# A change to a kernel

A Trainium2 kernel in raw Bass. Each change is traced through the code before it is run; then its result is given, and at the end why.

## The inputs

From the reference program:

~~~python
kernel_name = 'mk_adaln_ffn_d2_seqx_r4_a8d453'
~~~

The reference program's inputs, by name, type and shape:

~~~text
x: float32 [16, 256, 256]
cond_1024: float32 [16, 256]
L0_cond_router_W: float32 [512, 8]
L0_cond_router_bias: float32 [8]
L0_cond_w1: float32 [256, 512]
L0_cond_w3: float32 [256, 512]
L0_cond_w2: float32 [512, 256]
L0_cond_W1e: float32 [8, 256, 256]
L0_cond_W2e: float32 [8, 256, 256]
L0_ffn_gamma: float32 [256]
L0_ffn_beta: float32 [256]
L0_ffn_w_q: float32 [2048, 256]
L0_ffn_keys: float32 [8, 64, 2, 128]
L0_ffn_key_in: float32 [4096, 256]
L0_ffn_key_out: float32 [4096, 256]
L1_cond_Wx: float32 [256, 1024]
L1_cond_Wh: float32 [256, 1024]
L1_cond_b: float32 [1024]
L1_ffn_ln1_g: float32 [256]
L1_ffn_ln1_b: float32 [256]
L1_ffn_w_qkv: float32 [256, 768]
L1_ffn_b_qkv: float32 [768]
L1_ffn_w_o: float32 [256, 256]
L1_ffn_b_o: float32 [256]
L1_ffn_ln2_g: float32 [256]
L1_ffn_ln2_b: float32 [256]
L1_ffn_gate_w: float32 [256, 8]
L1_ffn_gate_b: float32 [8]
L1_ffn_W1: float32 [8, 256, 1024]
L1_ffn_b1: float32 [8, 1024]
L1_ffn_W2: float32 [8, 1024, 256]
L1_ffn_b2: float32 [8, 256]
~~~

## The kernel

This version passes the check below. Parts that the changes do not touch are left out, as marked.

~~~python
import concourse.bass as bass
from concourse import mybir
from contextlib import ExitStack
NB, T, D = 16, 256, 256
N = NB * T
class Program:
    def __init__(self, nc, ctx):
        self.nc, self.ctx = nc, ctx
        self.q = {k: [] for k in ("tensor", "vector", "scalar", "gpsimd", "sync")}
        self.sem = {k: ctx.enter_context(nc.semaphore("s_" + k)) for k in self.q}
        self.count = {k: 0 for k in self.q}
        self.seen = {k: {} for k in self.q}
# ... lines 13 to 15 left out
    def wait(self, eng, after):
        for tok in after:
            if tok is None:
                continue
            sem, v = tok
            if self.seen[eng].get(id(sem), 0) < v:
                self.seen[eng][id(sem)] = v
                self.q[eng].append(lambda e, sem=sem, v=v: e.wait_ge(sem, v))
    def op(self, eng, f, *after, sig=True):
        self.wait(eng, after)
        if not sig:
            self.q[eng].append(f)
            return None
        self.count[eng] += 1
        s = self.sem[eng]
        self.q[eng].append(lambda e: f(e).then_inc(s, 1))
        return (s, self.count[eng])
    def new_sem(self, name):
        s = self.ctx.enter_context(self.nc.semaphore(name))
        self.dma_count[id(s)] = 0
        self.dsems.append(s)
        return s
    def dma(self, eng, out, in_, sem, *after):
        self.wait(eng, after)
        self.dma_count[id(sem)] += 16
        self.q[eng].append(lambda e: e.dma_start(out, in_).then_inc(sem, 16))
        return (sem, self.dma_count[id(sem)])
# ... lines 43 to 52 left out
        self.t, self.words, self.at = t, words, 0
    def take(self, *dims, dt=None):
        n = 1
        for d in dims:
            n *= d
        half = dt is not None and mybir.dt.size(dt) == 2
        w = (n + 1) // 2 if half else n
        w = (w + 7) // 8 * 8
        v = self.t[:, self.at:self.at + w]
        self.at += w
        assert self.at <= self.words, (self.at, self.words)
        if dt is not None:
            v = v.bitcast(dt)
        v = v[:, 0:n]
        if len(dims) == 2:
            v = v.rearrange("p (a b) -> p a b", a=dims[0])
        elif len(dims) == 3:
            v = v.rearrange("p (a b c) -> p a b c", a=dims[0], b=dims[1])
        elif len(dims) == 4:
            v = v.rearrange("p (a b c d) -> p a b c d", a=dims[0], b=dims[1], c=dims[2])
        return v
def build(nc, I, out, dbg=None):
    f32, f16, u32 = mybir.dt.float32, mybir.dt.float16, mybir.dt.uint32
    ALU, ACT, AX = mybir.AluOpType, mybir.ActivationFunctionType, mybir.AxisListType
    WORDS = 53200
    ctx = ExitStack()
    with ctx:
        P = Program(nc, ctx)
        arena = Arena(ctx.enter_context(nc.sbuf_tensor("arena", [128, WORDS], f32)), WORDS)
        ps = ctx.enter_context(nc.psum_tensor("ps", [128, 4096], f32))
        x1d = nc.dram_tensor("x1_scratch", [T, NB, D], f32, kind="Internal").ap()
        x2d = nc.dram_tensor("x2_scratch", [32, 128, D], f32, kind="Internal").ap()
        xsd = nc.dram_tensor("xs_scratch", [9216, D], f32, kind="Internal").ap()
        ysd = nc.dram_tensor("ys_scratch", [9216, D], f32, kind="Internal").ap()
        op, dma = P.op, P.dma
        take = arena.take
        def take_at(at, *dims, dt=None):
            keep, arena.at = arena.at, at
            v = take(*dims, dt=dt)
            arena.at = keep
            return v
        def bank(b, n=1):
            return ps[:, 512 * b:512 * (b + n)]
        free = [()] * 8
        def mm(o, l, r, start, stop, *after, sig=False):
            return op("tensor", lambda e: e.matmul(o, l, r, start=start, stop=stop), *after, sig=sig)
        def tr(o, i, *after, sig=False):
            return op("tensor", lambda e: e.transpose(o, i, ident), *after, sig=sig)
        def act(o, i, fn, *after, bias=0.0, scale=1.0, acc=None):
            if acc is None:
                return op("scalar", lambda e: e.activation(o, i, fn, bias=bias, scale=scale), *after)
            return op("scalar", lambda e: e.activation(o, i, fn, bias=bias, scale=scale, accum_out=acc), *after)
        def tt(o, a, b, alu, *after):
            return op("vector", lambda e: e.tensor_tensor(o, a, b, alu), *after)
        def ts(o, a, s1, s2, o0, o1, *after):
            if o1 is None:
                return op("vector", lambda e: e.tensor_scalar(o, a, s1, None, o0), *after)
            return op("vector", lambda e: e.tensor_scalar(o, a, s1, s2, o0, o1), *after)
        def stt(o, a, s, b, o0, o1, *after):
            return op("vector", lambda e: e.scalar_tensor_tensor(o, a, s, b, o0, o1), *after)
        def cp(o, i, *after):
            return op("vector", lambda e: e.tensor_copy(o, i), *after)
        def red(o, i, alu, *after, neg=False):
            return op("vector", lambda e: e.tensor_reduce(o, i, AX.X, alu, negate=neg), *after)
        def mx8(o, i, *after):
            return op("vector", lambda e: e.max(o, i), *after)
        def ix8(o, m, v, *after):
            return op("vector", lambda e: e.max_index(o, m, v), *after)
        def recip(o, i, *after):
            return op("vector", lambda e: e.reciprocal(o, i), *after)
        def load(tile, name, *after, eng="sync"):
            s = P.new_sem("l_" + name)
            return dma(eng, tile, I[name], s, *after)
        def barrier():
            toks = [(P.sem[k], P.count[k]) for k in P.q if P.count[k]]
            for k in P.q:
                P.wait(k, toks)
        ident = take(128)
        t_id = load(ident, "ident")
        iota8 = take(8)
        t_i8 = load(iota8, "iota8")
# ... lines 134 to 270 stand in the diff
        ba = take(2)
        gb = [load(ga, "gamma"), load(ba, "beta")]
        mv = take(2, 2)
        t = cp(mv, mv0, t)
        a_, b_ = take(2), take(2)
        t = act(a_, mv[:, :, 1], ACT.Sqrt, t, t_eps, bias=epst)
        t = recip(a_, a_, t)
        t = tt(a_, a_, ga, ALU.mult, t, *gb)
        t = tt(b_, mv[:, :, 0], a_, ALU.mult, t)
        t_ab = tt(b_, ba, b_, ALU.subtract, t)
        if dbg:
            s = P.new_sem("dbg0")
            dma("sync", dbg["xcT"], xcT, s)
        if dbg and dbg.get('upto') == 1:
            return finish()
        bf16 = mybir.dt.bfloat16
        Kc = take(2, 1024)
        Wx = take(2, 1024)
        W3 = take(3, 2, 1024, dt=bf16)
        lb = take(8)
        h0 = take(2, 16)
        mark = arena.at
        wq, kT, Wh = take(16, 256), take(16, 64), take(2, 1024)
        wr_ = take(2, 1024)
        t_k = [load(wq, "wq"), load(kT, "keysT")]
        t_wx = [load(Wx, "Wx"), load(Wh, "Wh"), load(lb, "lb"), load(h0, "h0T")]
        for c in range(2):
            for g in range(16):
                b = 2 * c + g // 8
                t = mm(bank(b)[:, 64 * (g % 8):64 * (g % 8) + 64], wq[:, g, 128 * c:128 * c + 128], kT[:, g, :],
                       True, True, *t_k, sig=(g % 8 == 7))
                if g % 8 == 7:
                    t_Kc = cp(Kc[:, c, 512 * (g // 8):512 * (g // 8) + 512], bank(b), t)
        t = ts(Wx[:, :, 768:1024], Wx[:, :, 768:1024], 2.0, None, ALU.mult, None, *t_wx)
        t = ts(lb[:, 6:8], lb[:, 6:8], 2.0, None, ALU.mult, None, t)
        t = ts(Wh[:, :, 0:768], Wh[:, :, 0:768], 0.5, None, ALU.mult, None, t)
        t = cp(W3[:, 0], Wh, t)
        t = tt(wr_, Wh, W3[:, 0], ALU.subtract, t)
        t = cp(W3[:, 1], wr_, t)
        t_W3 = tt(W3[:, 2], wr_, W3[:, 1], ALU.subtract, t)
        t_h0 = ts(h0, h0, 2.0, None, ALU.mult, None, t)
        barrier()
        arena.at = mark
# ... lines 314 to 318 left out
        X = take(128, 64, dt=f16)
# ... lines 320 to 338 left out
        s_xr = [P.new_sem(f"xr{i}") for i in range(2)]
        s_x1 = [P.new_sem(f"x1{i}") for i in range(2)]
        t_c = op("vector", lambda e: e.memset(cst, 0.0))
        barrier()
        free = [()] * 8
        V = {"X_read": None, "G": [None] * 16, "out": [None] * 16, "xW": [None, None], "xW_read": [None, None],
# ... lines 345 to 365 left out
        def topk(blk):
# ... lines 367 to 371 left out
            for g in range(16):
                t2 = ix8(I8[:, g, :], S8[:, g, :], ps[:, 64 * g:64 * g + 64], t1)
# ... lines 374 to 384 left out
            t2 = t1
# ... lines 386 to 395 left out
            io = iota8.unsqueeze(1).to_broadcast([128, 64, 8])
# ... lines 397 to 407 left out
            t2 = red(ss, es, ALU.add, t_es)
            t2 = recip(ss, ss, t2)
            t2 = tt(es, es, ss.unsqueeze(2).to_broadcast([128, 8, 8]), ALU.mult, t2)
            V["Z"] = cp(Z[:, 2], dup(es.rearrange("p a b -> p (a b)")), t2)
        def ztrans():
            for i in range(3):
                t = tr(bank(0)[:, 128 * i:128 * i + 128], Z[:, i].rearrange("p a b -> p (a b)"), V["Z"], *free[0],
                       sig=(i == 2))
# ... lines 416 to 420 left out
            for i in range(4):
                t2 = ts(xh16[:, i], R3[:, 0], -32.0 * i, None, ALU.add, None, t1)
            t2 = cp(xl16, R3[:, 1], t1)
            t2 = cp(wv[:, 0], R3[:, 2], t1)
            V["sp"] = tt(wv[:, 1], R3[:, 2], wv[:, 0], ALU.subtract, t2)
        def xbuild():
            for i in range(4):
                t3 = tt(X[:, 32 * i:32 * i + 32, :], iot, xh16[:, i].unsqueeze(1).to_broadcast([128, 32, 64]),
                        ALU.is_equal, V["sp"], t_iot, V["X_read"])
                yield 1
            t3 = tt(Y12[:, 1], iot, xl16.unsqueeze(1).to_broadcast([128, 32, 64]), ALU.is_equal, V["sp"])
            yield 1
            for i in range(2):
                t3 = tt(Y12[:, i], Y12[:, 1], wv[:, i].unsqueeze(1).to_broadcast([128, 32, 64]), ALU.mult, t3)
# ... lines 435 to 449 left out
        def outmm(jp):
            for j in (2 * jp, 2 * jp + 1):
                t = mm(bank(7)[:, 0:256], G[:, j, :], kout[:, j, :], j == 0, j == 31, V["A"], t_kout, *free[7],
                       sig=(j % 2 == 1))
# ... lines 454 to 482 left out
        def split_h(src, n, after):
# ... lines 484 to 486 left out
            t2 = cp(h3[:, n, :, 1], hr, t)
# ... lines 488 to 581 left out
        for t_ in range(8 * NBLK - 16, 8 * NBLK - 8):
# ... lines 583 to 587 left out
        for t_ in range(8 * NBLK - 8, 8 * NBLK):
# ... lines 589 to 591 left out
        if dbg:
            dma("sync", dbg["hT"], xcT, P.new_sem("dbg1"))
        if dbg and dbg.get('upto') == 3:
            return finish()
        arena.at = after_a
        hall = take(32, 256)
# ... lines 598 to 605 left out
        t_g = [load(gw, "gate_w"), load(gb_, "gate_b")]
        lgt = take(32, 8)
        stt6, mv1, rstd = take(32, 6), take(32, 2), take(32)
        free = [()] * 8
        hT = xcT.rearrange("p c (t b) -> p c t b", b=16)
        for m in range(32):
            q, thf = m // 2, m % 2
            b = m % 4
            for c in range(2):
                t = tr(bank(b)[:, 128 * c:128 * c + 128], hT[:, c, 128 * thf:128 * thf + 128, q], *free[b],
                       sig=(c == 1))
# ... lines 617 to 623 left out
        arena_m = arena.at
# ... lines 625 to 629 left out
        NP = 4
# ... lines 631 to 635 left out
        on, oT = take(2, 256), take(2, 256)
# ... lines 637 to 639 left out
        s_i = [P.new_sem(f"xi{i}") for i in range(NXB)]
        s_o = [P.new_sem(f"xo{i}") for i in range(NXB)]
        t_xo = [None] * NXB
        free = [()] * 8
        R = {k: None for k in ("xh", "h1T", "kT", "on", "oT", "h2")}
# ... lines 645 to 687 left out
        def post(sq):
# ... lines 689 to 711 left out
            t_x = []
# ... lines 713 to 715 left out
            for j in range(2):
# ... lines 717 to 721 left out
                t2 = op("vector", lambda e, m=m: e.bn_stats(stt6[:, m], hall[:, m]), t1)
                t3 = tt(xb[x], xb[x], hall[:, m], ALU.add, t1, t_x[j])
# ... lines 724 to 729 left out
            for m in (2 * sq, 2 * sq + 1):
                t2 = ts(hall[:, m], hall[:, m], mv1[:, m, 0:1], rstd[:, m:m + 1], ALU.subtract, ALU.mult, t1)
# ... lines 732 to 752 left out
        t_e, t_pt, t_tr, t_pv = {}, {}, {}, {}
        def scores(n):
# ... lines 755 to 762 left out
            for hh in range(2):
                t2 = act(Pp[n % NP][:, hh], bank(b)[:, 256 * hh:256 * hh + 256], ACT.Exp, t1, t_tr.get(n - NP),
# ... lines 765 to 770 left out
        def transposes(n):
            b = 4 + n % 2
            for a in range(4):
                t = tr(bank(b)[:, 128 * a:128 * a + 128], Pp[n % NP][:, a // 2, 128 * (a % 2):128 * (a % 2) + 128], t_e[n],
                       *free[b], sig=(a == 3))
            t_tr[n] = t
            t_pt[n] = cp(PT[n % NP], bank(b).rearrange("p (a b) -> p a b", a=4), t, t_pv.get(n - NP))
            free[b] = (t_pt[n],)
        def values(n):
            sq, qb, p_ = n // 16, n // 8 % 2, n % 8
            i = sq % 2
            for a in range(4):
                h, kb = 2 * p_ + a // 2, a % 2
                t = mm(bank(6 + i)[:, 256 * qb + 16 * h:256 * qb + 16 * h + 16], PT[n % NP][:, a],
                       vv[i][:, kb, 16 * h:16 * h + 16], kb == 0, kb == 1, t_pt[n], Q["v"][i], *free[6 + i], sig=(a == 3))
# ... lines 786 to 788 left out
        for _ in pre(0):
# ... lines 790 to 792 left out
        for n in range(NU + 3):
            if n < NU:
                if n % 16 == 0:
                    for _ in gp:
                        pass
                    gp = pre(n // 16 + 1) if n // 16 < 15 else iter(())
                scores(n)
            if 2 <= n < NU + 2:
                transposes(n - 2)
            if n >= 3:
                values(n - 3)
                if (n - 3) % 16 == 15:
                    for _ in gq:
                        pass
                    gq = post((n - 3) // 16)
            next(gp, None)
            next(gq, None)
        for _ in gq:
            pass
        t_lg = Q["lg"]
        t_x2 = list(t_xo)
        for k in P.q:
            P.wait(k, t_x2)
# ... lines 816 to 822 stand in the diff
            t_w1 = dma("sync", Wr1[:, e], I["W1"][:, e].rearrange("p a b -> p (a b)"), s_w[0])
# ... lines 824 to 834 stand in the diff
        o1, o2, oo = take(32, 8), take(32, 8), take(32, 8)
        dd = take(32)
        cum, tot, pre_ = take(32, 8), take(32, 8), take(32, 8)
        cnt8, cntu, nb8, end8 = take(8), take(8, dt=u32), take(8), take(8)
        cmp_ = take(72, 8)
        sf = take(2, 32)
        eidf = take(72)
        assert arena.at <= after_a
        free = [()] * 8
        t = t_lg
        for m in range(32):
            t1 = mx8(mm8[:, m], lgt[:, m], t)
        for m in range(32):
            t2 = ix8(ii8[:, m], mm8[:, m], lgt[:, m], t1)
        t = cp(ii8f, ii8, t2)
# ... lines 850 to 897 stand in the diff
        arena.at = base
        Wb1, Wb2 = [take(2, 1024) for _ in range(2)], [take(8, 256) for _ in range(2)]
        assert arena.at <= after_a
        arena.at = after_a
        NX = 4
        xs = [take(256) for _ in range(NX)]
        hb = [take(2, 128) for _ in range(2)]
        hid = [take(8, 128) for _ in range(2)]
        yb = [take(256) for _ in range(NX)]
        bb1 = [take(8) for _ in range(2)]
        b2r = take(8, 256)
        assert arena.at <= after_a + 8192
        t_b2 = load(b2r, "b2")
        s_xs = [P.new_sem(f"xs{i}") for i in range(NX)]
        s_y = [P.new_sem(f"y{i}") for i in range(NX)]
        free = [()] * 8
        E = {"xs": {}, "xsr": [None] * NX, "w1": {}, "w2": {}, "w1r": [None, None], "w2r": [None, None], "br": [(), ()],
             "hb": {}, "hbr": [None, None], "hid": {}, "hidr": [None, None], "y": [None] * NX}
        def xs_load(n):
            E["xs"][n] = dma("sync", xs[n % NX], xsd[128 * n:128 * n + 128, :], s_xs[n % NX], E["xsr"][n % NX], t_sc)
        reg = {}
        def copy1(n):
            i = n % 2
            def first(e):
# ... lines 922 to 928 stand in the diff
                r = e.value_load(eid[0:1, n:n + 1], min_val=0, max_val=7)
                return e.activation(Wb2[i].rearrange("p a b -> p (a b)").unsqueeze(1), Wr2[:, bass.ds(r, 1)], ACT.Copy)
            E["w2"][n] = op("scalar", second, t_w2, t_eid, E["w2r"][i])
        def head(n):
            i = n % 2
            for c in range(2):
                t = tr(bank(i)[:, 128 * c:128 * c + 128], xs[n % NX][:, 128 * c:128 * c + 128], E["xs"][n], *free[i],
                       sig=(c == 1))
            E["xsr"][n % NX] = t
            for c in range(2):
                E["hb"][n] = act(hb[i][:, c], bank(i)[:, 128 * c:128 * c + 128], ACT.Identity, t, E["hbr"][i],
                                 bias=lnp[:, 3, c:c + 1], scale=lnp[:, 2, c:c + 1])
            free[i] = (E["hb"][n],)
        def up(n):
            i = n % 2
            for f in range(8):
                b = 2 + 2 * i + f // 4
                o = bank(b)[:, 128 * (f % 4):128 * (f % 4) + 128]
                for k in range(2):
                    t = mm(o, Wb1[i][:, k, 128 * f:128 * f + 128], hb[i][:, k], k == 0, k == 1, E["w1"][n], E["hb"][n],
                           *free[b], sig=(k == 1))
                if f == 3:
                    for g in range(4):
                        t1 = ts(hid[i][:, g], bank(b)[:, 128 * g:128 * g + 128], bb1[i][:, g:g + 1], 0.0, ALU.add, ALU.max,
                                t, E["hidr"][i])
                    free[b] = (t1,)
                if f == 7:
                    for g in range(4):
                        t2 = act(hid[i][:, 4 + g], bank(b)[:, 128 * g:128 * g + 128], ACT.Relu, t, E["hidr"][i], E["w1"][n],
                                 bias=bb1[i][:, 4 + g:5 + g])
                    free[b] = (t2,)
            E["w1r"][i] = E["hbr"][i] = t
            E["br"][i] = (t1, t2)
            E["hid"][n] = (t1, t2)
        def down(n):
            i = n % 2
            o = bank(6 + i)[:, 0:256]
            for f in range(8):
                t = mm(o, hid[i][:, f], Wb2[i][:, f], f == 0, f == 7, *E["hid"][n], E["w2"][n], *free[6 + i], sig=(f == 7))
            E["w2r"][i] = E["hidr"][i] = t
            t = op("vector", lambda e: e.tensor_tensor(yb[n % NX].unsqueeze(1), o.unsqueeze(1), b2r[:, bass.ds(reg[n], 1)],
                                                       ALU.add), t, t_b2, E["y"][n % NX])
            free[6 + i] = (t,)
            E["y"][n % NX] = dma("sync", ysd[128 * n:128 * n + 128, :], yb[n % NX], s_y[n % NX], t)
        for n in range(3):
            xs_load(n)
        copy1(0)
        head(0)
        for n in range(NBK + 1):
            if n < NBK:
                if n + 1 < NBK:
                    head(n + 1)
                    copy1(n + 1)
                copy2(n)
                up(n)
            if n:
                down(n - 1)
# ... lines 986 to 1013 stand in the diff
    def kp(a, k):
        return np.ascontiguousarray(a.reshape(k, 128, *a.shape[1:]).swapaxes(0, 1))
    def rep(a):
        return np.ascontiguousarray(np.broadcast_to(a.reshape(1, -1), (128, a.size)))
    x = i["x"]
    cond = i["cond_1024"]
    cT = kp(np.ascontiguousarray(cond.T), 2)
    d = {
        "xT": kp(np.ascontiguousarray(x.transpose(2, 1, 0)).reshape(256, N), 2),
        "xtb": np.ascontiguousarray(x.transpose(1, 0, 2)).reshape(32, 128, 256),
        "condT": np.ascontiguousarray(np.tile(cT, (1, 1, 8))),
        "h0T": cT,
        "rW": kp(i["L0_cond_router_W"], 4),
        "rb": rep(i["L0_cond_router_bias"]),
        "w1": kp(i["L0_cond_w1"], 2), "w3": kp(i["L0_cond_w3"], 2), "w2": kp(i["L0_cond_w2"], 4),
        "W1e": np.ascontiguousarray(i["L0_cond_W1e"].reshape(8, 2, 128, 256).transpose(2, 0, 1, 3)),
        "W2e": np.ascontiguousarray(i["L0_cond_W2e"].reshape(8, 2, 128, 256).transpose(2, 0, 1, 3)),
        "gamma": np.ascontiguousarray(i["L0_ffn_gamma"].reshape(2, 128).T),
        "beta": np.ascontiguousarray(i["L0_ffn_beta"].reshape(2, 128).T),
        "wq": kp(i["L0_ffn_w_q"], 16),
# ... lines 1034 to 1046 left out
        "b1": np.ascontiguousarray(i["L1_ffn_b1"].reshape(8, 8, 128).transpose(2, 0, 1)),
# ... lines 1048 to 1050 left out
        "tri": np.triu(np.ones((128, 128), np.float32), 1),
        "iota72": np.tile(np.arange(72, dtype=np.float32), (128, 1)),
        "iota8": np.tile(np.arange(8, dtype=np.float32), (128, 1)),
# ... lines 1054 to 1071 left out
~~~

## The check

Each version is built for the chip and then run in the instruction-level simulator with its race detector on. The run must end, and the outputs must be finite and agree with the reference within bounds. A version can fail by a data race, a semaphore race, a deadlock, NaN or inf, wrong values, a read of memory that it has not written, or a refusal by the build. The simulator fills memory that was never written with NaN and refuses most reads of bytes that still belong to an earlier tile.

## Change 1, to the kernel above

~~~diff
--- before.py
+++ after.py
@@ -134,137 +134,268 @@
         epst = take(1)
         t_eps = op("vector", lambda e: e.memset(epst, 1e-5))
         base = arena.at
-        zt = take_at(WORDS - 2304, 2304)
-        t_z = op("gpsimd", lambda e: e.memset(zt, 0.0))
-        s_z = P.new_sem("zero")
-        for i in range(8):
-            t_zero = dma("scalar", xsd.rearrange("(p n) d -> p (n d)", p=128)[:, 2304 * i:2304 * i + 2304], zt, s_z, t_z)
         def finish():
             P.wait("sync", [(v, P.dma_count[id(v)]) for v in P.dsems])
             P.emit(ctx.enter_context(nc.Block()))
+        NBK = 72
+        tri, ones, i72 = take(128), take(128), take(72)
+        slot, g12, eid = take(2, 32, dt=u32), take(2, 32), take(72, dt=u32)
+        base = arena.at
         xcT = take(2, N)
         after_a = arena.at
-        xT = [take(2, 512) for _ in range(2)]
-        s_xT = [P.new_sem(f"xT{i}") for i in range(2)]
+        xT, xtok, sh = take(2, N), take(32, 256), take(32, 256)
+        zt = take_at(after_a + 16384, 2304)
+        t_z = op("gpsimd", lambda e: e.memset(zt, 0.0))
+        w1, w3, w2 = take(2, 512), take(2, 512), take(4, 256)
+        we_at = arena.at
+        W1e, W2e = take(8, 512), take(8, 512)
+        silu_s, hs = take(512), take(4, 512)
+        scratch = arena.at
+        arena.at = base
         cT, rW, rb = take(2, 128), take(4, 8), take(8)
+        TL = take(8)
+        sg, sl, m8, i8f = take(32, 8), take(32, 8), take(32, 8), take(32, 8)
+        i8 = take(32, 8, dt=u32)
+        o1, o2, oo = take(32, 8), take(32, 8), take(32, 8)
+        cum, tot, pre_ = take(32, 8), take(32, 8), take(32, 8)
+        cnt8, cntu, nb8, end8 = take(8), take(8, dt=u32), take(8), take(8)
+        cmp_ = take(72, 8)
+        sf, eidf = take(2, 32), take(72)
+        dn, fl, rr = take(32), take(32), take(32)
+        assert arena.at <= after_a
+        arena.at = scratch
         t_r = [load(cT, "condT"), load(rW, "rW"), load(rb, "rb")]
-        w1, w3, w2 = take(2, 512), take(2, 512), take(4, 256)
-        t_xT = {}
-        def load_x(s, *after):
-            t_xT[s] = dma("sync", xT[s % 2], I["xT"][:, :, 512 * s:512 * (s + 1)], s_xT[s % 2], *after)
-        load_x(0)
-        t_w = [load(w1, "w1"), load(w3, "w3"), load(w2, "w2")]
-        W1e, W2e = take(8, 2, 256), take(8, 2, 256)
-        t_e = [load(W1e, "W1e"), load(W2e, "W2e")]
-        load_x(1)
-        TL = take(8)
-        comb = take(4, 8)
-        sg, sl, m8, oh = take(4, 8), take(4, 8), take(4, 8), take(2, 4, 8)
-        i8 = take(4, 8, dt=u32)
-        i8f, sel, dn, fl, rr = take(4, 8), take(2, 4, 8), take(4), take(4), take(4)
-        sv = take(2, 4)
-        silu_s, hs = take(512), take(4, 512)
-        he = [take(2, 512) for _ in range(2)]
-        acc = take(4, 256)
-        st = take(2, 8, 6)
-        for k in range(2):
-            t = mm(bank(0)[:, 0:8], cT[:, k, :], rW[:, 2 + k, :], k == 0, k == 1, *t_r, sig=(k == 1))
-        t_TL = cp(TL, bank(0)[:, 0:8], t)
-        free[0] = (t_TL,)
-        t_acc_read = None
-        t_he = [(), ()]
-        t_hs_read = None
-        t_bn = None
-        for s in range(8):
-            x_ = xT[s % 2]
-            for j in range(4):
+        s_xT = [P.new_sem(f"xT{i}") for i in range(8)]
+        t_xT = [dma("sync", xT[:, :, 512 * i:512 * i + 512], I["xT"][:, :, 512 * i:512 * i + 512], s_xT[i])
+                for i in range(8)]
+        t_w = [load(w1, "w1", t_xT[1]), load(w3, "w3"), load(w2, "w2")]
+        t_tri = [load(tri, "tri"), load(i72, "iota72")]
+        s_z = P.new_sem("zero")
+        for i in range(8):
+            t_zero = dma("sync", xsd.rearrange("(p n) d -> p (n d)", p=128)[:, 2304 * i:2304 * i + 2304], zt, s_z, t_z,
+                         t_xT[7])
+        t_tok = dma("sync", xtok, I["xtb"].rearrange("m p d -> p m d"), P.new_sem("xtok"), t_z)
+        t_e = [dma("sync", w.rearrange("p e (a b) -> p e a b", a=2), I[n_], P.new_sem(n_), t_tok)
+               for n_, w in (("W1e", W1e), ("W2e", W2e))]
+        t_one = op("vector", lambda e: e.memset(ones, 1.0))
+        def assign(o1, o2, oo, cum, tot, pre_, cnt8, cntu, nb8, end8, cmp_, sf, eidf, t):
+            t_oo = tt(oo, o1, o2, ALU.add, t)
+            oof = oo.rearrange("p a b -> p (a b)")
+            t = mm(bank(6)[:, 0:256], tri, oof, True, True, t_oo, *t_tri, *free[6], sig=True)
+            t3 = mm(bank(7)[:, 0:256], ones, oof, True, True, t_oo, t_one, *free[7], sig=True)
+            t_cum = cp(cum, bank(6)[:, 0:256].rearrange("p (a b) -> p a b", b=8), t)
+            t_tot = cp(tot, bank(7)[:, 0:256].rearrange("p (a b) -> p a b", b=8), t3)
+            free[6], free[7] = (t_cum,), (t_tot,)
+            for e in range(8):
+                t = op("vector", lambda v, e=e: v.tensor_tensor_scan(pre_[:, :, e], ones[:, 0:32], tot[:, :, e], 0.0,
+                                                                     ALU.mult, ALU.add), t_tot, t_one)
+            t = ts(cnt8, pre_[:, 31, :], 127.0, None, ALU.add, None, t)
+            t = cp(cntu, cnt8, t)
+            t = ts(cntu, cntu, 7, None, ALU.logical_shift_right, None, t)
+            t = cp(nb8, cntu, t)
+            t_end = op("vector", lambda v: v.tensor_tensor_scan(end8, ones[:, 0:8], nb8, 0.0, ALU.mult, ALU.add), t)
+            t = tt(nb8, end8, nb8, ALU.subtract, t_end)
+            t = ts(nb8, nb8, 128.0, None, ALU.mult, None, t)
+            t = tt(pre_, pre_, tot, ALU.subtract, t)
+            t = tt(cum, cum, pre_, ALU.add, t)
+            t = tt(cum, cum, nb8.unsqueeze(1).to_broadcast([128, 32, 8]), ALU.add, t)
+            for i, o_ in enumerate((o1, o2)):
+                t2 = tt(pre_, cum, o_, ALU.mult, t)
+                t = red(sf[:, i], pre_, ALU.add, t2)
+            t_slot = cp(slot, sf, t)
+            t = tt(cmp_, end8.unsqueeze(1).to_broadcast([128, 72, 8]), i72.unsqueeze(2).to_broadcast([128, 72, 8]),
+                   ALU.is_le, t_slot)
+            t = red(eidf, cmp_, ALU.add, t)
+            t = ts(eidf, eidf, 7.0, None, ALU.min, None, t)
+            return t_slot, cp(eid, eidf, t)
+        def scatter(name, src, *after):
+            s_sc = P.new_sem(name)
+            P.wait("gpsimd", after)
+            for m in range(32):
                 for k in range(2):
-                    t = mm(bank(0)[:, 8 * j:8 * j + 8], x_[:, k, 128 * j:128 * j + 128], rW[:, k, :], k == 0, k == 1,
-                           t_xT[s], *free[0], sig=(j == 3 and k == 1))
-            lg = bank(0)[:, 0:32].rearrange("p (a b) -> p a b", a=4)
-            t = tt(sl, lg, TL.unsqueeze(1).to_broadcast([128, 4, 8]), ALU.add, t, t_TL)
-            free[0] = (t,)
-            t_s = act(sg, sl, ACT.Sigmoid, t)
-            t = tt(sl, sg, rb.unsqueeze(1).to_broadcast([128, 4, 8]), ALU.add, t_s)
-            for j in range(4):
-                t1 = mx8(m8[:, j, :], sl[:, j, :], t)
-            for j in range(4):
-                t1 = ix8(i8[:, j, :], m8[:, j, :], sl[:, j, :], t1)
-            t = cp(i8f, i8, t1)
-            io = iota8.unsqueeze(1).to_broadcast([128, 4, 8])
+                    P.dma_count[id(s_sc)] += 16
+                    P.q["gpsimd"].append(lambda e, m=m, k=k: e.indirect_dma_start(
+                        xsd, bass.IndirectOffsetOnAxis(ap=slot[:, k, m:m + 1], axis=0), src[:, m], None)
+                        .then_inc(s_sc, 16))
+            return (s_sc, P.dma_count[id(s_sc)])
+        def gather(dst, m, sem, *after):
+            P.wait("gpsimd", after)
             for k in range(2):
-                t1 = tt(oh[:, k], i8f[:, :, k:k + 1].to_broadcast([128, 4, 8]), io, ALU.is_equal, t, t_i8)
-                t1 = tt(sel[:, k], oh[:, k], sg, ALU.mult, t1)
-                t1 = red(sv[:, k], sel[:, k], ALU.add, t1)
-            t = tt(dn, sv[:, 0], sv[:, 1], ALU.add, t1)
-            t = ts(fl, dn, 1e-9, None, ALU.is_gt, None, t)
-            t = ts(rr, dn, 1e-9, None, ALU.add, None, t)
-            t = recip(rr, rr, t)
-            t = tt(rr, rr, fl, ALU.mult, t)
-            t = ts(fl, fl, -0.5, 0.5, ALU.mult, ALU.add, t)
-            rrb = rr.unsqueeze(2).to_broadcast([128, 4, 8])
-            flb = fl.unsqueeze(2).to_broadcast([128, 4, 8])
-            t = tt(sel[:, 0], sel[:, 0], sel[:, 1], ALU.add, t)
-            t = tt(sel[:, 0], sel[:, 0], rrb, ALU.mult, t)
-            t = tt(oh[:, 0], oh[:, 0], oh[:, 1], ALU.add, t)
-            t = tt(oh[:, 0], oh[:, 0], flb, ALU.mult, t)
-            t_comb = tt(comb, oh[:, 0], sel[:, 0], ALU.add, t)
+                P.dma_count[id(sem)] += 16
+                P.q["gpsimd"].append(lambda e, k=k: e.indirect_dma_start(
+                    dst[:, k], None, ysd, bass.IndirectOffsetOnAxis(ap=slot[:, k, m:m + 1], axis=0)).then_inc(sem, 16))
+            return (sem, P.dma_count[id(sem)])
+        F = {"hs": None, "w2": None}
+        t_sh = {}
+        def shared(s):
+            x_ = xT[:, :, 512 * s:512 * s + 512]
             for c in range(4):
-                for w, b in ((w1, 2), (w3, 3)):
+                u = 2 * (c % 2)
+                for w, b in ((w1, u), (w3, u + 1)):
                     for k in range(2):
                         t = mm(bank(b), w[:, k, 128 * c:128 * c + 128], x_[:, k, :], k == 0, k == 1, t_xT[s],
                                *t_w, *free[b], sig=(k == 1))
-                    if b == 2:
+                    if b == u:
                         t_u = t
-                t_si = act(silu_s, bank(2), ACT.Silu, t_u, t_hs_read)
-                t_hs = tt(hs[:, c, :], silu_s, bank(3), ALU.mult, t_si, t)
-                t_hs_read = t_hs
-                free[2], free[3] = (t_si,), (t_hs,)
+                t_si = act(silu_s, bank(u), ACT.Silu, t_u, F["hs"])
+                F["hs"] = t_hs = tt(hs[:, c, :], silu_s, bank(u + 1), ALU.mult, t_si, t, F["w2"])
+                free[u], free[u + 1] = (t_si,), (t_hs,)
             for j in range(4):
+                b = 4 + j // 2
                 for c in range(4):
-                    t = mm(bank(4 + j // 2)[:, 256 * (j % 2):256 * (j % 2) + 256], hs[:, c, 128 * j:128 * j + 128],
-                           w2[:, c, :], c == 0, c == 3, t_hs, *free[4 + j // 2], sig=(c == 3))
+                    t = mm(bank(b)[:, 256 * (j % 2):256 * (j % 2) + 256], hs[:, c, 128 * j:128 * j + 128],
+                           w2[:, c, :], c == 0, c == 3, t_hs, *free[b], sig=(c == 3))
                 if j % 2:
-                    b = 4 + j // 2
-                    t_acc = act(acc[:, j - 1:j + 1, :], bank(b).rearrange("p (a b) -> p a b", a=2), ACT.Copy, t,
-                                t_acc_read)
-                    free[b] = (t_acc,)
-            for e in range(8):
-                h_ = he[e % 2]
-                for c in range(2):
-                    b = 2 + c
-                    for k in range(2):
-                        t = mm(bank(b), W1e[:, e, k, 128 * c:128 * c + 128], x_[:, k, :], k == 0, k == 1, t_e[0],
-                               *free[b], sig=(k == 1))
-                    t_h = act(h_[:, c, :], bank(b), ACT.Gelu, t, *t_he[e % 2])
-                    free[b] = (t_h,)
+                    t_sh[s] = act(sh[:, 4 * s + j - 1:4 * s + j + 1, :], bank(b).rearrange("p (a b) -> p a b", a=2),
+                                  ACT.Copy, t, t_zero)
+                    free[b] = (t_sh[s],)
+            F["w2"] = t
+        shared(0)
+        for k in range(2):
+            t = mm(bank(7)[:, 0:8], cT[:, k, :], rW[:, 2 + k, :], k == 0, k == 1, *t_r, sig=(k == 1))
+        t_TL = cp(TL, bank(7)[:, 0:8], t)
+        free[7] = (t_TL,)
+        for m in range(32):
+            for k in range(2):
+                t = mm(bank(6)[:, 8 * m:8 * m + 8], xT[:, k, 128 * m:128 * m + 128], rW[:, k, :], k == 0, k == 1,
+                       t_xT[m // 4], sig=(m == 31 and k == 1))
+        lg = bank(6)[:, 0:256].rearrange("p (a b) -> p a b", a=32)
+        t = tt(sl, lg, TL.unsqueeze(1).to_broadcast([128, 32, 8]), ALU.add, t, t_TL)
+        free[6] = (t,)
+        t_s = act(sg, sl, ACT.Sigmoid, t)
+        shared(1)
+        t = tt(sl, sg, rb.unsqueeze(1).to_broadcast([128, 32, 8]), ALU.add, t_s)
+        for j in range(32):
+            t1 = mx8(m8[:, j, :], sl[:, j, :], t)
+        for j in range(32):
+            t1 = ix8(i8[:, j, :], m8[:, j, :], sl[:, j, :], t1)
+        t = cp(i8f, i8, t1)
+        io = iota8.unsqueeze(1).to_broadcast([128, 32, 8])
+        for k, o_ in enumerate((o1, o2)):
+            t1 = tt(o_, i8f[:, :, k:k + 1].to_broadcast([128, 32, 8]), io, ALU.is_equal, t, t_i8)
+            t1 = tt(oo, o_, sg, ALU.mult, t1)
+            t1 = red(g12[:, k], oo, ALU.add, t1)
+        t_sv = t1
+        t_slot, t_eid = assign(o1, o2, oo, cum, tot, pre_, cnt8, cntu, nb8, end8, cmp_, sf, eidf, t_sv)
+        t = tt(dn, g12[:, 0], g12[:, 1], ALU.add, t_eid)
+        t = ts(fl, dn, 1e-9, None, ALU.is_gt, None, t)
+        t = ts(rr, dn, 1e-9, None, ALU.add, None, t)
+        t = recip(rr, rr, t)
+        t = tt(rr, rr, fl, ALU.mult, t)
+        t = ts(fl, fl, -0.5, 0.5, ALU.mult, ALU.add, t)
+        t = tt(g12, g12, rr.unsqueeze(1).to_broadcast([128, 2, 32]), ALU.mult, t)
+        t_g12 = tt(g12, g12, fl.unsqueeze(1).to_broadcast([128, 2, 32]), ALU.add, t)
+        t_sc = scatter("scatter0", xtok, t_slot, t_zero, t_tok)
+        for s in range(2, 5):
+            shared(s)
+        NX = 8
+        Wa1, Wa2 = [take(2, 256) for _ in range(2)], [take(2, 256) for _ in range(2)]
+        xs = [sh[:, 20 + i] for i in range(NX)]
+        hb, hid = [take(2, 128) for _ in range(2)], [take(2, 128) for _ in range(2)]
+        yb = [take(256) for _ in range(4)]
+        s_xs = [P.new_sem(f"axs{i}") for i in range(NX)]
+        s_y = [P.new_sem(f"ay{i}") for i in range(4)]
+        A = {"xs": {}, "xsr": [None] * NX, "w1": {}, "w2": {}, "w1r": [None, None], "w2r": [None, None],
+             "hb": {}, "hbr": [None, None], "hid": {}, "hidr": [None, None], "y": [None] * 4}
+        def a_load(n):
+            A["xs"][n] = dma("sync", xs[n % NX], xsd[128 * n:128 * n + 128, :], s_xs[n % NX], A["xsr"][n % NX], t_sc)
+        def a_head(n):
+            i = n % 2
+            for c in range(2):
+                t = tr(bank(i)[:, 128 * c:128 * c + 128], xs[n % NX][:, 128 * c:128 * c + 128], A["xs"][n], t_id,
+                       *free[i], sig=(c == 1))
+            A["xsr"][n % NX] = t
+            A["hb"][n] = act(hb[i], bank(i)[:, 0:256].rearrange("p (a b) -> p a b", a=2), ACT.Copy, t, A["hbr"][i])
+            free[i] = (A["hb"][n],)
+        a_reg = {}
+        def a_copy1(n):
+            i = n % 2
+            def first(e):
+                a_reg[n] = e.value_load(eid[0:1, n:n + 1], min_val=0, max_val=7)
+                return e.tensor_copy(Wa1[i].rearrange("p a b -> p (a b)").unsqueeze(1), W1e[:, bass.ds(a_reg[n], 1)])
+            A["w1"][n] = op("vector", first, t_eid, *t_e, A["w1r"][i])
+        def a_copy2(n):
+            i = n % 2
+            A["w2"][n] = op("vector", lambda e: e.tensor_copy(Wa2[i].rearrange("p a b -> p (a b)").unsqueeze(1),
+                                                              W2e[:, bass.ds(a_reg[n], 1)]), A["w2r"][i])
+        def a_up(n):
+            i = n % 2
+            for c in range(2):
+                for k in range(2):
+                    t = mm(bank(2 + i)[:, 128 * c:128 * c + 128], Wa1[i][:, k, 128 * c:128 * c + 128], hb[i][:, k],
+                           k == 0, k == 1, A["w1"][n], A["hb"][n], *free[2 + i], sig=(c == 1 and k == 1))
+            A["w1r"][i] = A["hbr"][i] = t
+            A["hid"][n] = t = act(hid[i], bank(2 + i)[:, 0:256].rearrange("p (a b) -> p a b", a=2), ACT.Gelu, t,
+                                  A["hidr"][i])
+            free[2 + i] = (t,)
+        def a_down(n):
+            i = n % 2
+            for c in range(2):
+                t = mm(bank(4 + i)[:, 0:256], hid[i][:, c], Wa2[i][:, c], c == 0, c == 1, A["hid"][n], A["w2"][n], *free[4 + i],
+                       sig=(c == 1))
+            A["w2r"][i] = A["hidr"][i] = t
+            t = cp(yb[n % 4], bank(4 + i)[:, 0:256], t, A["y"][n % 4])
+            free[4 + i] = (t,)
+            A["y"][n % 4] = dma("sync", ysd[128 * n:128 * n + 128, :], yb[n % 4], s_y[n % 4], t)
+        for n in range(7):
+            a_load(n)
+        a_copy1(0)
+        a_copy2(0)
+        a_head(0)
+        for n in range(NBK + 1):
+            if n + 1 < NBK:
+                a_head(n + 1)
+                a_copy1(n + 1)
+            if n < NBK:
+                a_up(n)
+            if n:
+                a_down(n - 1)
+            if n + 1 < NBK:
+                a_copy2(n + 1)
+            if n + 7 < NBK:
+                a_load(n + 7)
+        t_ys = list(A["y"])
+        arena.at = after_a + 8192
+        ya = [take(2, 256) for _ in range(16)]
+        assert arena.at == after_a + 16384
+        arena.at = we_at
+        ya += [take(2, 256) for _ in range(16)]
+        assert arena.at == we_at + 8192
+        arena.at = WORDS - 256
+        st = take(2, 8, 6)
+        s_g = [P.new_sem(f"ag{i}") for i in range(8)]
+        t_y = {}
+        for m in range(32):
+            t_y[m // 4] = gather(ya[m], m, s_g[m // 4], *t_ys)
+        stats = []
+        def combine(s):
+            for m in range(4 * s, 4 * s + 4):
+                t = stt(sh[:, m], ya[m][:, 0], g12[:, 0, m:m + 1], sh[:, m], ALU.mult, ALU.add, t_sh[s], t_y[s], t_g12)
+                t = stt(sh[:, m], ya[m][:, 1], g12[:, 1, m:m + 1], sh[:, m], ALU.mult, ALU.add, t)
+            while stats:
+                c_, s_, o_, t_ = stats.pop(0)
+                F["bn"] = op("vector", lambda e, c_=c_, s_=s_, o_=o_: e.bn_stats(st[:, c_, s_, :], o_), t_)
+            for c in range(2):
+                b = 6 + c
                 for j in range(4):
-                    b = 4 + j
-                    o = bank(b)[:, 0:256]
-                    for c in range(2):
-                        t = mm(o, h_[:, c, 128 * j:128 * j + 128], W2e[:, e, c, :], c == 0, c == 1, t_h, t_e[1],
-                               *free[b], sig=(c == 1))
-                    t_a = stt(acc[:, j, :], o, comb[:, j, e:e + 1], acc[:, j, :], ALU.mult, ALU.add, t, t_acc, t_comb)
-                    free[b] = (t_a,)
-                t_acc = t_a
-                t_he[e % 2] = (t,)
-            if s + 2 < 8:
-                load_x(s + 2, t_he[0][0], t_he[1][0])
-            for c in range(2):
-                b = c
-                for j in range(4):
-                    t = tr(bank(b)[:, 128 * j:128 * j + 128], acc[:, j, 128 * c:128 * c + 128], t_acc, t_id, *free[b],
-                           sig=(j == 3))
+                    t1 = tr(bank(b)[:, 128 * j:128 * j + 128], sh[:, 4 * s + j, 128 * c:128 * c + 128], t, *free[b],
+                            sig=(j == 3))
                 o = xcT[:, c, 512 * s:512 * s + 512]
-                t_x = act(o, bank(b), ACT.Copy, t, scale=1.0 / 3.0)
+                t_x = act(o, bank(b), ACT.Copy, t1, scale=1.0 / 3.0)
                 free[b] = (t_x,)
-                t_bn = op("vector", lambda e, c=c, s=s, o=o: e.bn_stats(st[:, c, s, :], o), t_x)
-            t_acc_read = t
+                stats.append((c, s, o, t_x))
+        shared(5)
+        shared(6)
+        combine(0)
+        combine(1)
+        shared(7)
+        for s in range(2, 8):
+            combine(s)
+        for c_, s_, o_, t_ in stats:
+            t_bn = op("vector", lambda e, c_=c_, s_=s_, o_=o_: e.bn_stats(st[:, c_, s_, :], o_), t_)
         mv0 = take(2, 2)
         for c in range(2):
             t = op("vector", lambda e, c=c: e.bn_aggr(mv0[:, c, :], st[:, c].rearrange("p a b -> p (a b)")), t_bn)
-        for k in P.q:
-            P.wait(k, [t_zero])
         barrier()
         arena.at = after_a
         ga = take(2)
@@ -816,7 +947,6 @@
         barrier()
         if dbg and dbg.get('upto') == 4:
             return finish()
-        NBK = 72
         Wr1, Wr2 = take_at(arena_m, 8, 2048), take_at(arena_m + 16384, 8, 2048)
         s_w = [P.new_sem(f"ew{i}") for i in range(2)]
         for e in range(8):
@@ -824,11 +954,7 @@
             t_w2 = dma("sync", Wr2[:, e], I["W2"][:, e].rearrange("p a b -> p (a b)"), s_w[1])
         arena.at = qkv_at
         b1 = take(8, 8)
-        tri, ones = take(128), take(128)
-        i72 = take(72)
-        t_g = [load(b1, "b1", eng="scalar"), load(tri, "tri", eng="scalar"), load(i72, "iota72", eng="scalar")]
-        t_one = op("vector", lambda e: e.memset(ones, 1.0))
-        slot, g12, eid = take(2, 32, dt=u32), take(2, 32), take(72, dt=u32)
+        t_g = [load(b1, "b1", eng="scalar")]
         assert arena.at <= qkv_at + 2048
         arena.at = base
         mm8, ii8, ii8f = take(32, 8), take(32, 8, dt=u32), take(32, 8)
@@ -850,48 +976,14 @@
         io = iota8.unsqueeze(1).to_broadcast([128, 32, 8])
         t2 = tt(o1, ii8f[:, :, 0:1].to_broadcast([128, 32, 8]), io, ALU.is_equal, t)
         t2 = tt(o2, ii8f[:, :, 1:2].to_broadcast([128, 32, 8]), io, ALU.is_equal, t)
-        t_oo = tt(oo, o1, o2, ALU.add, t2)
-        oof = oo.rearrange("p a b -> p (a b)")
-        t = mm(bank(3)[:, 0:256], tri, oof, True, True, t_oo, *t_g, sig=True)
-        t3 = mm(bank(4)[:, 0:256], ones, oof, True, True, t_oo, t_one, sig=True)
         g1, g2 = g12[:, 0], g12[:, 1]
-        t1 = tt(dd, mm8[:, :, 1], mm8[:, :, 0], ALU.subtract, t_oo)
+        t1 = tt(dd, mm8[:, :, 1], mm8[:, :, 0], ALU.subtract, t2)
         t1 = act(g2, dd, ACT.Exp, t1)
-        t_cum = cp(cum, bank(3)[:, 0:256].rearrange("p (a b) -> p a b", b=8), t)
-        t_tot = cp(tot, bank(4)[:, 0:256].rearrange("p (a b) -> p a b", b=8), t3)
-        for e in range(8):
-            t = op("vector", lambda v, e=e: v.tensor_tensor_scan(pre_[:, :, e], ones[:, 0:32], tot[:, :, e], 0.0, ALU.mult,
-                                                                 ALU.add), t_tot, t_one)
-        t = ts(cnt8, pre_[:, 31, :], 127.0, None, ALU.add, None, t)
-        t = cp(cntu, cnt8, t)
-        t = ts(cntu, cntu, 7, None, ALU.logical_shift_right, None, t)
-        t = cp(nb8, cntu, t)
-        t_end = op("vector", lambda v: v.tensor_tensor_scan(end8, ones[:, 0:8], nb8, 0.0, ALU.mult, ALU.add), t)
-        t = tt(nb8, end8, nb8, ALU.subtract, t_end)
-        t = ts(nb8, nb8, 128.0, None, ALU.mult, None, t)
-        t = tt(pre_, pre_, tot, ALU.subtract, t)
-        t = tt(cum, cum, pre_, ALU.add, t)
-        t = tt(cum, cum, nb8.unsqueeze(1).to_broadcast([128, 32, 8]), ALU.add, t)
-        for i, o_ in enumerate((o1, o2)):
-            t2 = tt(pre_, cum, o_, ALU.mult, t)
-            t = red(sf[:, i], pre_, ALU.add, t2)
-        t_slot = cp(slot, sf, t)
-        t = tt(cmp_, end8.unsqueeze(1).to_broadcast([128, 72, 8]), i72.unsqueeze(2).to_broadcast([128, 72, 8]), ALU.is_le,
-               t_slot)
-        t = red(eidf, cmp_, ALU.add, t)
-        t = ts(eidf, eidf, 7.0, None, ALU.min, None, t)
-        t_eid = cp(eid, eidf, t)
+        t_slot, t_eid = assign(o1, o2, oo, cum, tot, pre_, cnt8, cntu, nb8, end8, cmp_, sf, eidf, t2)
+        t_sc = scatter("scatter1", hall, t_slot)
         t1 = ts(g1, g2, 1.0, None, ALU.add, None, t1)
         t1 = recip(g1, g1, t1)
-        t1 = tt(g2, g2, g1, ALU.mult, t1)
-        s_sc = P.new_sem("scatter")
-        P.wait("gpsimd", (t_slot, t_zero))
-        for m in range(32):
-            for k in range(2):
-                P.dma_count[id(s_sc)] += 16
-                P.q["gpsimd"].append(lambda e, m=m, k=k: e.indirect_dma_start(
-                    xsd, bass.IndirectOffsetOnAxis(ap=slot[:, k, m:m + 1], axis=0), hall[:, m], None).then_inc(s_sc, 16))
-        t_sc = (s_sc, P.dma_count[id(s_sc)])
+        t_g12 = tt(g2, g2, g1, ALU.mult, t1)
         for k in P.q:
             P.wait(k, [t_sc])
         barrier()
@@ -922,7 +1014,8 @@
                 reg[n] = e.value_load(eid[0:1, n:n + 1], min_val=0, max_val=7)
                 return e.tensor_copy(Wb1[i].rearrange("p a b -> p (a b)").unsqueeze(1), Wr1[:, bass.ds(reg[n], 1)])
             op("vector", first, t_w1, t_eid, E["w1r"][i], *E["br"][i])
-            E["w1"][n] = op("vector", lambda e: e.tensor_copy(bb1[i].unsqueeze(1), b1[:, bass.ds(reg[n], 1)]))
+            E["w1"][n] = op("vector", lambda e: e.tensor_copy(bb1[i].unsqueeze(1), b1[:, bass.ds(reg[n], 1)]),
+                            *t_g)
         def copy2(n):
             i = n % 2
             def second(e):
@@ -986,28 +1079,24 @@
             if n + 3 < NBK:
                 xs_load(n + 3)
         t_ys = list(E["y"])
-        arena.at = base
-        NG = 8
-        ya = [take(2, 256) for _ in range(NG)]
-        xo = [take(256) for _ in range(NG)]
-        s_g = [P.new_sem(f"g{i}") for i in range(NG)]
-        s_x2 = [P.new_sem(f"x2{i}") for i in range(NG)]
-        s_out = [P.new_sem(f"out{i}") for i in range(NG)]
-        t_gr, t_out = [None] * NG, [None] * NG
-        for m in range(32):
-            q, thf = m // 2, m % 2
-            i = m % NG
-            for k in range(2):
-                P.wait("gpsimd", (t_gr[i], *t_ys))
-                P.dma_count[id(s_g[i])] += 16
-                P.q["gpsimd"].append(lambda e, m=m, k=k, i=i: e.indirect_dma_start(
-                    ya[i][:, k], None, ysd, bass.IndirectOffsetOnAxis(ap=slot[:, k, m:m + 1], axis=0)).then_inc(s_g[i], 16))
-            t_y = (s_g[i], P.dma_count[id(s_g[i])])
-            t = dma("sync", xo[i], x2d[m], s_x2[i], t_out[i], *t_x2)
-            t = stt(xo[i], ya[i][:, 0], g12[:, 0, m:m + 1], xo[i], ALU.mult, ALU.add, t, t_y)
-            t = stt(xo[i], ya[i][:, 1], g12[:, 1, m:m + 1], xo[i], ALU.mult, ALU.add, t)
-            t_gr[i] = t
-            t_out[i] = dma("sync", out[q, 128 * thf:128 * thf + 128, :], xo[i], s_out[i], t)
+        arena.at = arena_m
+        ya = [take(2, 256) for _ in range(32)]
+        xo = [take(256) for _ in range(32)]
+        s_g = [P.new_sem(f"g{i}") for i in range(8)]
+        s_x2 = [P.new_sem(f"x2{i}") for i in range(8)]
+        s_out = P.new_sem("out")
+        t_x2 = {}
+        for g in range(8):
+            t_x2[g] = dma("sync", arena.t[:, arena_m + 16384 + 1024 * g:arena_m + 17408 + 1024 * g]
+                          .rearrange("p (a b) -> p a b", a=4), x2d[4 * g:4 * g + 4].rearrange("m p d -> p m d"), s_x2[g],
+                          E["w2"][NBK - 1])
+        for g in range(8):
+            for m in range(4 * g, 4 * g + 4):
+                t_y = gather(ya[m], m, s_g[g], *t_ys)
+            for m in range(4 * g, 4 * g + 4):
+                t = stt(xo[m], ya[m][:, 0], g12[:, 0, m:m + 1], xo[m], ALU.mult, ALU.add, t_x2[g], t_y, t_g12)
+                t = stt(xo[m], ya[m][:, 1], g12[:, 1, m:m + 1], xo[m], ALU.mult, ALU.add, t)
+                dma("sync", out[m // 2, 128 * (m % 2):128 * (m % 2) + 128, :], xo[m], s_out, t)
         finish()
 def layout(i):
     import numpy as np
~~~

### Trace

1. The hunks, in order.
 - Start of build: `tri`, `ones`, `i72`, `slot`, `g12`, `eid` move below `base`. `xT`, `xtok`, `sh` become whole tensors. `zt` moves onto the start of `sh`. Routing covers 32 tiles at once in bank 6.
 - New `assign`, `scatter`, `gather`. The dense expert loop becomes a sorted loop of 72 blocks on banks 0-5, with sems `axs`, `ay`, `ag`. `combine` uses banks 6 and 7. The final wait on `t_zero` goes.
 - `NBK` moves up; `b1` alone stays at `qkv_at`.
 - The second routing uses `assign` (banks 6, 7) and `scatter1`, which no longer waits on `t_zero`.
 - `copy1` gains `*t_g`.
 - The last combine takes `ya`, `xo` at `arena_m`, with 8 `g`, 8 `x2` and one `out` semaphore.

2. Addresses in words. `ident` 128, `iota8` 8, `epst` 8 give 144. The tables add 128+128+72+64+64+72 = 528, so `base` = 672 and `after_a` = 8864. `xT` ends at 17056, `xtok` at 25248, `sh` at 33440, w1/w3/w2 at 36512 (`we_at`), W1e/W2e at 44704, `silu_s` and `hs` at 47264. Wa1/Wa2 add 2048, hb/hid 1024, yb 1024, ending at 51360. `st` sits at 52944..53040 and `mv0` ends at 53048, under 53200. The router scratch is 256+32+8+8, then 1280, 768, 768, 32, 576, 64, 72, 96 = 3960 words, inside the 8192 of `xcT`. Both asserts on `ya` hold: 16 tiles of 512 are 8192.

3. Later phases start 528 words higher. `Wr2` ends at `arena_m + 32768`. The visible pieces before `arena_m` are `hall` 8192, the 2048 at `qkv_at`, and `lgt`, `stt6`, `mv1`, `rstd` with 544: 8864+8192+2048+544 = 19648, giving 52416. The left-out takes may use up to 784 words. Lines 598 to 605 and the recurrent phase's takes are left out, so this total and that phase's cannot be closed; a residual risk of H.

4. Does `zt` clash with `sh`? `zt` covers 25248..27552, which is `sh[:, 0:9]`. The eight stores read it; the act in `shared` writes `sh` with `t, t_zero`, and `t_zero` is the full count 128. The stores wait on `t_z`. 8 x 2304 = 18432 words per partition is all of `xsd`. Closed, and that same act wait replaces the removed wait at the end.

5. Does `xs = sh[:, 20 + i]` collide with the shared output? Tiles 20 to 27 belong to `shared(5)` and `shared(6)`, issued after the block loop. Shared 0 to 4 write tiles 0 to 19. The act of `shared(5)` waits a matmul token later on the TensorE queue than every `a_head` transpose; the Trainium skill states that matmuls complete in program order. Each transpose waited on its own load. Closed.

6. Load ring: loads 0..6 come first, and trip n loads n+7. Trip 0 loads 7 into slot 7, unused. Trip 1 loads 8 into slot 0 with `xsr[0]` from `a_head(0)`. Trip 64 loads 71. Semaphore `axs0` is raised for load 8 only after transpose 0, which waited for 16. No two loads share a semaphore in flight. Closed.

7. Block loop, trip 30: `a_head(31)` uses bank 1, whose reader is the act of 29; it writes `hb[1]` after `hbr[1]` = up(29). `a_copy1(31)` waits `w1r[1]` = up(29). `a_up(30)` uses bank 2 and writes `hid[0]` after down(28). `a_down(29)` uses bank 5. `a_copy2(31)` comes after it and waits `w2r[1]` = down(29). `a_reg[31]` is set earlier in the same vector queue. Trip 72 runs only `a_down(71)`, whose `A["w2"][71]` was set at trip 70. Closed.

8. Does `yb` hold? Slot n%4: `cp` waits `A["y"][n % 4]`, then the store waits the copy. `t_ys` therefore carries the final counts of all four, 18 x 16 = 288 each.

9. Gathers: `ya[0..15]` overlay `xtok`. The scatter's completion is waited by the first `a_load`, and the chain through transposes and stores reaches `t_ys`. `ya[16..31]` overlay W1e/W2e, read by vector copies that precede `a_down(71)`'s copy, whose token store 71 waited. Eight gathers share `s_g[m // 4]`, but only the total 128 is waited. Closed by `gather(ya[m], m, s_g[m // 4], *t_ys)`.

10. Operands without direct waits. `rb` is read by vector after `t_s`; `*t_r` was waited by TensorE before the `TL` matmul, whose token vector waited. `i72` likewise comes through `*t_tri` on the `tri` matmul. `W2e` in `a_copy2` follows the `*t_e` of `a_copy1` on the same queue. Closed.

11. PSUM: `shared` uses pairs 0/1 and 2/3 with `*free[b]`, then 4 and 5, read only after j odd. Two groups in one bank run one after the other, so `first_mm` clearing the bank's bits hurts neither. Router groups in bank 6 are sequential too. `assign` waits `*free[6]` and `*free[7]`; `combine` waits what `assign` leaves. `free` is an outer list, replaced after barriers and looked up by closures when called. Closed.

12. `combine(0)` writes `xcT` over the router scratch. Its act waits transposes, which wait the vector chain after all of `assign` and the weights. TensorE's reads of `rW` and `oo` are earlier on its queue. `stats` entries of s are popped in the next combine; the two for s=7 go in the last loop, giving `t_bn`. Closed.

13. Values. Old weight per selected expert: `fl + sv*rr`; new `g12*rr + fl` with the same `rr` and `fl`. `xtb` and `xT` both order tokens as t*16+b. The most blocks 8192 rows can need with eight paddings is under 72 x 128 = 9216. Rows not scattered are zero in the first pass and zero or old finite tokens in the second, and are never gathered. `ysd` is fully written. `base` to `after_a` is still exactly the 8192 needed by Wb1/Wb2.

14. Second scatter: is the missing `t_zero` a gap? Zeroing preceded `scatter0`, whose end preceded the loads, and barriers follow. `slot` is rewritten after vector waited every gather `t_y`. `b1` reaches vector by the new `*t_g`. Closed.

15. Final phase: `ya` overlays Wr1, last read by `copy1(71)`, before down(71) on vector, covered by `t_ys`. `t_x2[g]` writes exactly the `xo` words `arena_m+16384+1024g`; it waits `E["w2"][NBK - 1]`, the last scalar read of Wr2. The `out` semaphore is waited only at its total. `x2d` stores were waited on every queue earlier. Closed.

16. Every wait names a token created earlier in program order, so no cycle exists. Delayed lambdas use `Wa1`, `W1e`, `eid`, `slot`, `st`; no printed line rebinds them to something else.

17. No fault is found. The riskiest access is the expert `xs` ring inside `sh`, closed by the TensorE token in the act of `shared(5)`. What remains is the unseen space sum of step 3 and the second set of 72 register loads on vector, whose limit the Trainium skill does not say. The forecast is a pass.

Verdict before the run: it passes the check (chance of passing: 83 in 100).

### Result

The version passed the check.

## Why change 1 passed

A near version failed with a data race:

~~~text
RaceCondition: Single-core race (core 0)
READ(arena) without proper synchronization with prior op WRITE(arena) that updates l_b1 to 16, but this READ only waited on l_b1 >= 0. The prior op is SDMA packets on HWDGE queue of Activation (qActDynamicHW) engines 0,1,2,3,4,5,6,7,8,9,10,11,12,13,14,15 (#0 on engine 0).
Prior Instruction I-53198 : ACT DMACopy wait:S[s_gpsimd]>=257 out=[dt.float32@arena_set+17064:[[53200, 128], [1, 64]]] in=[dt.float32@in_b1_set:[[64, 128], [1, 64]]] queue=qActDynamicHW mode=Copy oob_is_err=True cce_op=AluOpType.bypass single_packet=False ant_dge_precooked=True  update:S[l_b1]+=16
[cut]
~~~

From that version to this one (the hunks that bear on the fault; 6 others are left out):

~~~diff
--- before.py
+++ after.py
@@ -1003,5 +1015,6 @@
                 return e.tensor_copy(Wb1[i].rearrange("p a b -> p (a b)").unsqueeze(1), Wr1[:, bass.ds(reg[n], 1)])
             op("vector", first, t_w1, t_eid, E["w1r"][i], *E["br"][i])
-            E["w1"][n] = op("vector", lambda e: e.tensor_copy(bb1[i].unsqueeze(1), b1[:, bass.ds(reg[n], 1)]))
+            E["w1"][n] = op("vector", lambda e: e.tensor_copy(bb1[i].unsqueeze(1), b1[:, bass.ds(reg[n], 1)]),
+                            *t_g)
         def copy2(n):
             i = n % 2
~~~

The easiest place to break was the load of `b1`. Before the change, `t_g` held the loads of `b1`, `tri` and `i72`. The matmul on `tri` waited on `*t_g`, and the vector copy into `cum` waited on that matmul, so vector was ordered behind `l_b1` before `copy1` ran.

The change leaves only `b1` in `t_g` and makes `assign` wait on `*t_tri` instead. Apart from `finish`, which waits on sync for every DMA semaphore at the end, no other printed line waits on `l_b1`. The new `*t_g` on the `tensor_copy` that reads `b1` replaces the lost path. The scalar and vector readers of `bb1` are ordered through `E["w1"][n]`.

The near version lacks only that argument in this place. Its message names the pair's semaphore: a READ that "only waited on l_b1 >= 0" against the Activation-queue copy from `in_b1_set` that raises `l_b1` to 16. The reading instruction's own line is cut; from the code it is the copy into `bb1`.

The deciding rule comes from the message and from the Trainium skill's page on DMA: only the full 16 means that all data has landed, and here the reader of `b1` has to be behind a wait for it on `l_b1`, directly or through a chain of tokens. The ring of eight in `sh` and the later combine keep their orders through printed tokens too.

On a chip. No chip run of this version is shown, and a pass in the simulator leaves that open.

The trace in hindsight. The forecast was right. Step 14 decided it with "`b1` reaches vector by the new `*t_g`", though it did not say that the old wait went through the `tri` matmul, and step 17 ranked the `xs` ring as riskier. The recounts agree: `base` 672, `after_a` 8864, scratch 3960, `yb` end 51360, counts 288 and 128. The message's offset 17064 for `b1` fits `hall` ending at 17056 with 8 words between. Step 3 rested on left-out takes; the pass settles that space and the second set of register loads build.

To carry over. When a change splits a list of load tokens and moves some tensors elsewhere, follow each remaining load to its first reader: the wait that covered it may have hung on a matmul that now waits only on the others.
